# Attention output path: the 32x32 block transpose reads the PV bank in PSUM directly, without the ScalarE staging copy

A Trainium2 kernel in raw Bass, reviewed for correctness before it was run.

## The reference

~~~python
import numpy as np
import jax
import jax.numpy as jnp
def _softmax(x, axis=-1):
    return jax.nn.softmax(x, axis=axis)
def _gelu(x):
    return jax.nn.gelu(x, approximate=True)
def _silu(x):
    return jax.nn.silu(x)
def _sigmoid(x):
    return jax.nn.sigmoid(x)
def _layernorm(x, axis=-1, eps=1e-05):
    m = jnp.mean(x, axis=axis, keepdims=True)
    v = jnp.var(x, axis=axis, keepdims=True)
    return (x - m) / jnp.sqrt(v + eps)
def _scatter_add(tgt, idx, src, axis=0):
    return tgt.at[idx].add(src)
def _segment_sum(src, seg, n):
    return jax.ops.segment_sum(src, seg, n)
kernel_name = 'mk_audio_tower_d1_tok_audfeat512_r4_428c8b'
def setup_inputs(seed: int=0):
    np.random.seed(seed)
    _w = jnp.asarray
    def _rec_inputs():
        import jax
        import jax.numpy as jnp
        _rk = jax.random.key(seed)
        x = 7.22013e-05 + 1.00017 * jax.random.normal(jax.random.fold_in(_rk, 1), (16, 512, 128), jnp.float32)
        return x
    x = _rec_inputs()
    def _L0_tok_setup():
        import jax, jax.numpy as jnp
        import numpy as np
        PATCH_SIZES = [8, 16, 32]
        STRIDE_RATIO = 0.5
        CTX = 512
        NUM_FEATURES = 128
        D_MODEL = 128
        BATCH = 32
        def _n_patches(p):
            s = max(1, int(p * STRIDE_RATIO))
            return (CTX - p) // s + 1
        def _extract_patches(x, patch_size, stride):
            n = (x.shape[1] - patch_size) // stride + 1
            idx = jnp.arange(n)[:, None] * stride + jnp.arange(patch_size)[None, :]
            w = x[:, idx, :]
            return w.reshape(x.shape[0], n, patch_size * x.shape[2])
        def _forward(x, W0, b0, pos0, W1, b1, pos1, W2, b2, pos2, scale_emb):
            params = [(W0, b0, pos0), (W1, b1, pos1), (W2, b2, pos2)]
            outs = []
            for i, (p, (W, b, pos)) in enumerate(zip(PATCH_SIZES, params)):
                s = max(1, int(p * STRIDE_RATIO))
                pt = _extract_patches(x, p, s)
                y = jnp.einsum('bnk,dk->bnd', pt, W) + b
                n = pt.shape[1]
                y = y + pos[:, :n, :] + scale_emb[i]
                outs.append(y)
            return jnp.concatenate(outs, axis=1)
        key = jax.random.key(seed)
        ks = jax.random.split(key, 12)
        inp = {'x': jax.random.normal(ks[0], (BATCH, CTX, NUM_FEATURES), dtype=jnp.float32)}
        for i, p in enumerate(PATCH_SIZES):
            k_in = p * NUM_FEATURES
            n = _n_patches(p)
            inp[f'W{i}'] = jax.random.normal(ks[1 + 3 * i], (D_MODEL, k_in), dtype=jnp.float32) / np.sqrt(k_in)
            inp[f'b{i}'] = jax.random.normal(ks[2 + 3 * i], (D_MODEL,), dtype=jnp.float32) / np.sqrt(k_in)
            inp[f'pos{i}'] = 0.02 * jax.random.normal(ks[3 + 3 * i], (1, n, D_MODEL), dtype=jnp.float32)
        inp['scale_emb'] = jax.random.normal(ks[10], (len(PATCH_SIZES), D_MODEL), dtype=jnp.float32)
        return inp
    _L0_tok_all = _L0_tok_setup()
    _L0_tok_in = {k: v for k, v in _L0_tok_all.items() if k in ('W0', 'b0', 'pos0', 'W1', 'b1', 'pos1', 'W2', 'b2', 'pos2', 'scale_emb')}
    del _L0_tok_all
    def _L0_attn_setup():
        import jax, jax.numpy as jnp
        import numpy as np
        from math import sqrt
        key = jax.random.key(seed)
        k1, k2, k3, k4 = jax.random.split(key, 4)
        bs, N, D, H = (2, 1024, 128, 8)
        z = jax.random.normal(k1, (bs, N, D), dtype=jnp.float32)
        w_qkv = jax.random.normal(k2, (3 * D, D), dtype=jnp.float32) * (1.0 / sqrt(D))
        w_agg = jax.random.normal(k3, (D, D), dtype=jnp.float32) * (1.0 / sqrt(D))
        b_agg = jax.random.normal(k4, (D,), dtype=jnp.float32) * 0.01
        return {'z': z, 'w_qkv': w_qkv, 'w_agg': w_agg, 'b_agg': b_agg}
    _L0_attn_all = _L0_attn_setup()
    _L0_attn_in = {k: v for k, v in _L0_attn_all.items() if k in ('w_qkv', 'w_agg', 'b_agg')}
    del _L0_attn_all
    def _L0_ffn_setup():
        import jax, jax.numpy as jnp
        import numpy as np
        NUM_EXPERTS = 8
        TOP_K = 2
        key = jax.random.key(seed)
        k0, k1, k2, k3, k4 = jax.random.split(key, 5)
        sl, bs, hs, ffn = (512, 2, 128, 512)
        T = sl * bs
        x = jax.random.normal(k0, (sl, bs, hs), jnp.float32)
        expert_weights = jax.random.uniform(k1, (T, TOP_K), jnp.float32)
        expert_indices = jax.random.randint(k2, (T, TOP_K), 0, NUM_EXPERTS)
        w1 = jax.random.normal(k3, (NUM_EXPERTS, hs, ffn), jnp.float32) * hs ** (-0.5)
        w2 = jax.random.normal(k4, (NUM_EXPERTS, ffn, hs), jnp.float32) * ffn ** (-0.5)
        return dict(x=x, expert_weights=expert_weights, expert_indices=expert_indices, w1=w1, w2=w2)
    _L0_ffn_all = _L0_ffn_setup()
    _L0_ffn_in = {k: v for k, v in _L0_ffn_all.items() if k in ('expert_weights', 'expert_indices', 'w1', 'w2')}
    del _L0_ffn_all
    return {'x': x, 'L0_tok_W0': _L0_tok_in['W0'], 'L0_tok_b0': _L0_tok_in['b0'], 'L0_tok_pos0': _L0_tok_in['pos0'], 'L0_tok_W1': _L0_tok_in['W1'], 'L0_tok_b1': _L0_tok_in['b1'], 'L0_tok_pos1': _L0_tok_in['pos1'], 'L0_tok_W2': _L0_tok_in['W2'], 'L0_tok_b2': _L0_tok_in['b2'], 'L0_tok_pos2': _L0_tok_in['pos2'], 'L0_tok_scale_emb': _L0_tok_in['scale_emb'], 'L0_attn_w_qkv': _L0_attn_in['w_qkv'], 'L0_attn_w_agg': _L0_attn_in['w_agg'], 'L0_attn_b_agg': _L0_attn_in['b_agg'], 'L0_ffn_expert_weights': _L0_ffn_in['expert_weights'], 'L0_ffn_expert_indices': _L0_ffn_in['expert_indices'], 'L0_ffn_w1': _L0_ffn_in['w1'], 'L0_ffn_w2': _L0_ffn_in['w2']}
def reference(x, L0_tok_W0, L0_tok_b0, L0_tok_pos0, L0_tok_W1, L0_tok_b1, L0_tok_pos1, L0_tok_W2, L0_tok_b2, L0_tok_pos2, L0_tok_scale_emb, L0_attn_w_qkv, L0_attn_w_agg, L0_attn_b_agg, L0_ffn_expert_weights, L0_ffn_expert_indices, L0_ffn_w1, L0_ffn_w2):
    import jax
    import jax.numpy as jnp
    def _L0_tok_ref(x, W0, b0, pos0, W1, b1, pos1, W2, b2, pos2, scale_emb):
        import jax, jax.numpy as jnp
        import numpy as np
        PATCH_SIZES = [8, 16, 32]
        STRIDE_RATIO = 0.5
        CTX = 512
        NUM_FEATURES = 128
        D_MODEL = 128
        BATCH = 32
        def _n_patches(p):
            s = max(1, int(p * STRIDE_RATIO))
            return (CTX - p) // s + 1
        def _extract_patches(x, patch_size, stride):
            n = (x.shape[1] - patch_size) // stride + 1
            idx = jnp.arange(n)[:, None] * stride + jnp.arange(patch_size)[None, :]
            w = x[:, idx, :]
            return w.reshape(x.shape[0], n, patch_size * x.shape[2])
        def _forward(x, W0, b0, pos0, W1, b1, pos1, W2, b2, pos2, scale_emb):
            params = [(W0, b0, pos0), (W1, b1, pos1), (W2, b2, pos2)]
            outs = []
            for i, (p, (W, b, pos)) in enumerate(zip(PATCH_SIZES, params)):
                s = max(1, int(p * STRIDE_RATIO))
                pt = _extract_patches(x, p, s)
                y = jnp.einsum('bnk,dk->bnd', pt, W) + b
                n = pt.shape[1]
                y = y + pos[:, :n, :] + scale_emb[i]
                outs.append(y)
            return jnp.concatenate(outs, axis=1)
        return _forward(x, W0, b0, pos0, W1, b1, pos1, W2, b2, pos2, scale_emb)
    def _L0_attn_ref(z, w_qkv, w_agg, b_agg):
        import jax, jax.numpy as jnp
        import numpy as np
        from math import sqrt
        bs, N, D = z.shape
        H = 8
        Dh = D // H
        qkv = jnp.einsum('bnd,ed->bne', z, w_qkv).reshape(bs, N, 3, H, Dh)
        q, k, v = jnp.moveaxis(qkv, 2, 0)
        q = q.transpose(0, 2, 1, 3)
        k = k.transpose(0, 2, 1, 3)
        v = v.transpose(0, 2, 1, 3)
        scores = jnp.einsum('bhnd,bhmd->bhnm', q, k) / sqrt(Dh)
        attn = jax.nn.softmax(scores, axis=-1)
        sa = jnp.einsum('bhnm,bhmd->bhnd', attn, v)
        sa = sa.transpose(0, 2, 1, 3).reshape(bs, N, H * Dh)
        out = jnp.einsum('bnd,ed->bne', sa, w_agg) + b_agg
        return out
    def _L0_ffn_ref(x, expert_weights, expert_indices, w1, w2):
        import jax, jax.numpy as jnp
        import numpy as np
        NUM_EXPERTS = 8
        TOP_K = 2
        in_shape = x.shape
        hs = in_shape[-1]
        x_flat = x.reshape(-1, hs)
        T = x_flat.shape[0]
        flat_ids = expert_indices.reshape(-1)
        order = jnp.argsort(flat_ids)
        bin_ids = flat_ids[order]
        token_ids = order // TOP_K
        xg = x_flat[token_ids]
        y = jnp.zeros_like(xg)
        for e in range(NUM_EXPERTS):
            h = jax.nn.gelu(xg @ w1[e], approximate=False)
            y = jnp.where((bin_ids == e)[:, None], h @ w2[e], y)
        w = expert_weights.reshape(-1)[order][:, None]
        out = jnp.zeros((T, hs), x.dtype).at[token_ids].add(w * y)
        return out.reshape(in_shape)
    h = _L0_tok_ref(x, L0_tok_W0, L0_tok_b0, L0_tok_pos0, L0_tok_W1, L0_tok_b1, L0_tok_pos1, L0_tok_W2, L0_tok_b2, L0_tok_pos2, L0_tok_scale_emb)
    h = h + _L0_attn_ref(_layernorm(h, axis=-1), L0_attn_w_qkv, L0_attn_w_agg, L0_attn_b_agg)
    h = h + _L0_ffn_ref(_layernorm(h, axis=-1), L0_ffn_expert_weights, L0_ffn_expert_indices, L0_ffn_w1, L0_ffn_w2)
    return h
_drawn_inputs = setup_inputs
def setup_inputs(seed=0):
    import zlib
    import numpy as np
    out = dict(_drawn_inputs(seed))
    spreads = {}
    factors = {'L0_tok_b0': 3.687,
     'L0_tok_pos0': 6.07,
     'L0_tok_b1': 5.791,
     'L0_tok_pos1': 8.0,
     'L0_tok_b2': 8.0,
     'L0_tok_pos2': 8.0,
     'L0_attn_b_agg': 8.0}
    for name, (base, spread) in spreads.items():
        noise = np.random.default_rng([zlib.crc32(name.encode()), seed]).standard_normal(out[name].shape)
        drawn = base * np.exp(spread * noise) if base else spread * noise
        out[name] = jnp.asarray(drawn.astype(out[name].dtype))
    for name, factor in factors.items():
        out[name] = (out[name] * factor).astype(out[name].dtype)
    return out
~~~

## The kernel before

This version passed the check below.

Parts that the change does not touch are left out, as marked.

~~~python
from contextlib import ExitStack
import concourse.bass as bass
from concourse import mybir
F32 = mybir.dt.float32
F32R = mybir.dt.float32r
I32 = mybir.dt.int32
U32 = mybir.dt.uint32
ALU = mybir.AluOpType
ACT = mybir.ActivationFunctionType
AX_X = mybir.AxisListType.X
P = 128
BATCH, CTX = 16, 512
PATCHES = (8, 16, 32)
N_SCALE = tuple((CTX - p) // (p // 2) + 1 for p in PATCHES)
N_AT = (0, N_SCALE[0], N_SCALE[0] + N_SCALE[1])
N = sum(N_SCALE)
N0, N1 = P, N - P
TILE_N = (N0, N1)
NE = N + 1
NB = -(-N // 32)
TAPS = sum(PATCHES)
TAP_AT = (0, PATCHES[0], PATCHES[0] + PATCHES[1])
GROUP = 8
GROUPS = BATCH // GROUP
HEADS, DH = 8, 16
HALF = HEADS // 2
EPS = 1e-5
PHASES = 4
T_FFN, TOP_K, EXPERTS, FFN = 1024, 2, 8, 512
FC = FFN // P
N_TILES = T_FFN * TOP_K // P + EXPERTS - 1
FFN_B = -(-T_FFN // N)
FJ = 2 * FFN_B
COLS = FJ * TOP_K
def ffn_rows(b, t):
    return max(0, min(TILE_N[t], T_FFN - N * b - P * t))
FFN_TILES = [(b, t) for b in range(FFN_B) for t in range(2) if ffn_rows(b, t)]
def table(b, t):
    return FFN_B * t + b
ROW = 132
ID = P
E0 = 7
ROUND_TILES = (3, 3, 3, 3, 3, 3, 3, 2)
ROUNDS = len(ROUND_TILES)
ROUND = max(ROUND_TILES)
TILES_BEFORE = [sum(ROUND_TILES[:n]) for n in range(ROUNDS + 1)]
assert TILES_BEFORE[-1] == N_TILES
WT_PARTS = ((0, 4), (4, 8), (8, 16), (16, 24), (24, 32), (32, 40), (40, 48), (48, 56))
X_SUBS = (1, 1)
X_PARTS = tuple((g, 0, 128 * m, 128 * m + 128) for g in range(GROUPS) for m in range(4))
UNITS = tuple(u for g in range(GROUPS) for u in (
    (0, g, ((0, 63, 0, 8),)), (0, g, ((63, 64, 0, 8),)), (1, g, ((0, 63, 0, 8),)), (2, g, ((0, 31, 0, 8),))))
FIRST = 4
UNIT_AT = {0: 0, 1: 127, 2: 190}
PLAN = {-2: (0, 14, 0, 0, 0), -1: (2, 5, 0, 0, 3), 0: (0, 12, 2, 5, 5), 1: (0, 12, 2, 5, 5), 2: (4, 8, 2, 5, 5),
        3: (0, 14, 4, 7, 7), 4: (6, 8, 4, 7, 7), 5: (6, 8, 4, 7, 7)}
KEEP = {}
C_IDENT, C_TRI, C_ONES, C_IOTA = 0, P, 2 * P, 3 * P
C_THR = C_IOTA + COLS * EXPERTS
C_LT = C_THR + P
C_TILE = C_LT + 64
C_SGN = C_TILE + N_TILES * EXPERTS
C_LOW = C_SGN + 1
C_IDS = C_LOW + 1
C_SEL = C_IDS + COLS
C_END = C_SEL + 2 * P
# ... lines 67 to 71 left out
LEFT = [s for u in range(FIRST, len(UNITS)) for s in steps_of(u)]
# ... lines 73 to 84 left out
UNIT_ENDS = unit_ends()
# ... lines 86 to 96 left out
def build(nc, x0, x1, wt, pos, bias, wqkv, wagg, bagg, consts, ew, ei, w1, w2, z0, out):
    with ExitStack() as ctx:
        def sb(name, shape, dt=F32):
            return ctx.enter_context(nc.sbuf_tensor(name, shape, dt))
        def sem(name):
            return ctx.enter_context(nc.semaphore(name))
        x_of = (x0, x1)
        bias_sb = sb("bias_sb", [P, 6])
        comb = sb("comb", [P, N])
        wqkv_sb = sb("wqkv_sb", [P, 5, P])
        wagg_sb = sb("wagg_sb", [P, P])
        bagg_sb = sb("bagg_sb", [P, P])
        c_sb = sb("c_sb", [P, C_END])
        sel_r = sb("sel_r", [P, 2, P], F32R)
        ident_r = sb("ident_r", [P, P], F32R)
        hT = sb("hT", [P, GROUPS, GROUP, N])
        h_sb = sb("h_sb", [P, 2, P])
        hb = sb("hb", [P, 4, 2, P])
        stats = sb("stats", [P, 2, 6])
        mv = sb("mv", [P, 2, 2])
        var_eps = sb("var_eps", [P, 2])
        rstd = sb("rstd", [P, 2])
        eps_t = sb("eps_t", [P, 2])
        mhalf_t = sb("mhalf_t", [P, 2])
        z_sb = sb("z_sb", [P, 2, P])
        zT = sb("zT", [P, N])
        q_a = sb("q_a", [P, 2, 2, NE], F32R)
        k_hi = sb("k_hi", [P, 2, 2, NE], F32R)
        k_lo = sb("k_lo", [P, 2, 2, NE], F32R)
        v_aug = sb("v_aug", [P, 2, 2, HEADS, 32])
        nmax = sb("nmax", [P, 2, HALF, 32], F32R)
        nmaxT = sb("nmaxT", [P, NE], F32R)
        probs = sb("probs", [P, 2, HALF, 2, NE])
        o_raw = sb("o_raw", [P, 2, NB, 32])
        warm = sb("warm", [P, 1])
        o_tok = sb("o_tok", [P, 2, NB, 32])
        rden = sb("rden", [P, 2, NB])
        o_sb = sb("o_sb", [P, NB, 2, DH])
        o_T = sb("o_T", [P, NB * 32])
        h1 = sb("h1", [P, 2, 2, P])
        h1k = sb("h1k", [P, FFN_B, 2, P])
        ew_sb = sb("ew_sb", [P, FJ, TOP_K])
        idx_u = sb("idx_u", [P, N_TILES], U32)
        counts = sb("counts", [P, 2, COLS, EXPERTS])
        ei_sb = sb("ei_sb", [P, FJ, TOP_K], I32)
        ei_f = sb("ei_f", [P, COLS])
        onehot = sb("onehot", [P, COLS, EXPERTS])
        ahead = [sb(f"ahead{i}", [P, 16 + COLS, EXPERTS]) for i in range(2)]
        rank = sb("rank", [P, COLS, EXPERTS])
        cmp_t = sb("cmp_t", [P, EXPERTS, 16])
        tiles_e = sb("tiles_e", [P, EXPERTS])
        lt_t = sb("lt_t", [P, EXPERTS, EXPERTS])
        base_e = sb("base_e", [P, EXPERTS])
        end_e = sb("end_e", [P, EXPERTS])
        base_s = sb("base_s", [P, EXPERTS])
        slot_f = sb("slot_f", [P, COLS])
        slot_u = sb("slot_u", [P, COLS], U32)
        te_t = sb("te_t", [P, N_TILES, EXPERTS])
        te_f = sb("te_f", [P, N_TILES])
        te_i = sb("te_i", [P, N_TILES], I32)
        zero = sb("zero", [P, P])
        stats2 = sb("stats2", [P, 2, 6])
        mv2 = sb("mv2", [P, 2, 2])
        var_eps2 = sb("var_eps2", [P, 2])
# ... lines 161 to 164 left out
        with nc.sbuf_tensor("x_raw0", x_shape(0), F32) as x_raw0, \
                nc.sbuf_tensor("x_hi0", x_shape(0), F32R) as x_hi0, \
                nc.sbuf_tensor("x_raw1", x_shape(1), F32) as x_raw1, \
                nc.sbuf_tensor("x_hi1", x_shape(1), F32R) as x_hi1, \
                nc.sbuf_tensor("w_raw", [P, TAPS, P], F32) as w_raw, \
                nc.sbuf_tensor("w_hi", [P, TAPS, P], F32R) as w_hi:
            pass
        with nc.sbuf_tensor("x_lo0", x_shape(0), F32R) as x_lo0, \
                nc.sbuf_tensor("x_gap0", x_shape(0), F32), \
                nc.sbuf_tensor("x_lo1", x_shape(1), F32R) as x_lo1, \
                nc.sbuf_tensor("x_gap1", x_shape(1), F32), \
                nc.sbuf_tensor("w_lo", [P, TAPS, P], F32R) as w_lo:
# ... lines 177 to 185 left out
        g_sb = sb("g_sb", [P, FJ, TOP_K, P])
        s_ps = ctx.enter_context(nc.psum_tensor("s_ps", [P, 4, 512], F32))
        m_ps = ctx.enter_context(nc.psum_tensor("m_ps", [P, 3, 512], F32))
        e_ps = ctx.enter_context(nc.psum_tensor("e_ps", [P, 512], F32))
        z_dram = nc.dram_tensor("z_slots", (N_TILES * P, ROW), F32, kind="Internal").ap()
        y_dram = nc.dram_tensor("y_rows", (T_FFN * TOP_K + N_TILES * P, P), F32, kind="Internal").ap()
        ident = c_sb[:, C_IDENT:C_IDENT + P]
        consts_in, small_in = sem("consts_in"), sem("small_in")
        wqkv_in, agg_in = sem("wqkv_in"), sem("agg_in")
        idx_in, ew_in = sem("idx_in"), sem("ew_in")
        x_in = [sem(f"x_in{m}") for m in range(len(X_PARTS))]
        wt_in = [sem(f"wt_in{s}") for s in range(len(WT_PARTS))]
        w1_in, w2_in = sem("w1_in"), sem("w2_in")
        zero_set, z_cleared = sem("zero_set"), sem("z_cleared")
        pads_set, psum_set = sem("pads_set"), sem("psum_set")
        consts_r = sem("consts_r")
        comb_ready = sem("comb_ready")
        w_hi_ready, w_lo_ready = sem("w_hi_ready"), sem("w_lo_ready")
        x_hi_ready, x_lo_ready = sem("x_hi_ready"), sem("x_lo_ready")
        tok_done, hT_ready = sem("tok_done"), sem("hT_ready")
        h_turned, h_ready = sem("h_turned"), sem("h_ready")
        stats_ready, mv_ready = sem("stats_ready"), sem("mv_ready")
        eps_added, rstd_ready, hb_ready = sem("eps_added"), sem("rstd_ready"), sem("hb_ready")
        z_ready, z_turned, zT_ready = sem("z_ready"), sem("z_turned"), sem("zT_ready")
        q_done, k_done, v_done = sem("q_done"), sem("k_done"), sem("v_done")
        q_hi_ready, q_ready = sem("q_hi_ready"), sem("q_ready")
        k_hi_ready, k_ready, v_ready = sem("k_hi_ready"), sem("k_ready"), sem("v_ready")
        s1_done, max_ready = sem("s1_done"), sem("max_ready")
        max_placed, nmaxT_ready = sem("max_placed"), sem("nmaxT_ready")
        s2_done, probs_ready = sem("s2_done"), sem("probs_ready")
        pv_done, o_raw_ready, o_tok_ready = sem("pv_done"), sem("o_raw_ready"), sem("o_tok_ready")
        rden_ready, o_ready, oT_ready = sem("rden_ready"), sem("o_ready"), sem("oT_ready")
        agg_done, h1_ready = sem("agg_done"), sem("h1_ready")
        stored = [sem(f"stored{i}") for i in range(2)]
        route = sem("route")
        onehot_ready, counted, counts_ready, routed = (
            sem("onehot_ready"), sem("counted"), sem("counts_ready"), sem("routed"))
        stats2_ready, mv2_ready = sem("stats2_ready"), sem("mv2_ready")
        eps2_added, rstd2_ready, z2_ready = sem("eps2_added"), sem("rstd2_ready"), sem("z2_ready")
        z2_twice, idx_ready = sem("z2_twice"), sem("idx_ready")
        y_in = [sem(f"y_in{t}") for t in range(2)]
        scattered = [sem(f"scattered{i}") for i in range(2)]
        zs_in, zs_turned, zsT_ready = sem("zs_in"), sem("zs_turned"), sem("zsT_ready")
        w1_ready, hid_done, hidT_ready = sem("w1_ready"), sem("hid_done"), sem("hidT_ready")
        y_done, y_ready, y_out = sem("y_done"), sem("y_ready"), sem("y_out")
        combined, final_out = sem("combined"), sem("final_out")
        block = ctx.enter_context(nc.Block())
        @block.sync
        def _(sp):
            def load_wt(n):
                lo, hi = WT_PARTS[n]
                sp.dma_start(w_raw[:, lo:hi], wt[:, lo:hi]).then_inc(wt_in[n], 16)
            def load_x(m):
                g, sub, lo, hi = X_PARTS[m]
                ms = slice(lo // PHASES, hi // PHASES)
                sp.dma_start(x_raw[g][:, sub, :, ms], x_of[g][:, sub, :, ms]).then_inc(x_in[m], 16)
            load_wt(0)
            load_x(0)
            load_x(1)
            load_wt(1)
            load_x(2)
# ... lines 247 to 293 left out
                if n == -1:
                    for i in range(2):
                        sp.wait_ge(scattered[i], 16 * TOP_K * len([b for b, t in FFN_TILES if b % 2 == i]))
                    sp.wait_ge(tok_done, len(UNITS))
                    load_zs(0)
                if n == 0:
                    load_zs(1)
                if 0 <= n < ROUNDS - 2:
                    load_zs(n + 2)
                if c == BATCH:
                    load_y()
                    for t in range(2):
                        sp.wait_ge(combined, FFN_B * TOP_K * (t + 1))
                        sp.dma_start(out[0:FFN_B].rearrange("b n d -> n b d")[P * t:P * t + TILE_N[t]],
                                     h1k[0:TILE_N[t], :, t, :]).then_inc(final_out, 16)
                if c > FFN_B:
                    store_h1(c - 1)
            sp.wait_ge(final_out, 32)
            for i in range(2):
                sp.wait_ge(stored[i], 32 * len([b for b in range(FFN_B, BATCH) if b % 2 == i]))
        @block.gpsimd
        def _(pool):
            g = nc.gpsimd
            g.memset(zero[:], 0.0).then_inc(zero_set, 1)
            g.memset(eps_t[:], EPS)
            g.memset(mhalf_t[:], -0.5)
            for part in (q_a, k_hi, k_lo):
                g.memset(part[:, :, :, N:NE].bitcast(F32), 0.0)
            g.memset(nmax[:].bitcast(F32), 0.0)
            g.memset(z2[:], 0.0)
            g.memset(o_raw[:], 1.0)
            g.memset(v_aug[:], 0.0).then_inc(pads_set, 1)
            pool.wait_ge(pads_set, 1)
            g.memset(v_aug[:, :, :, :, DH:DH + 1], 1.0).then_inc(pads_set, 1)
            def stage1(b):
                if b == 0:
                    pool.wait_ge(agg_in, 32)
                pool.wait_ge(mv_ready, b * 2 + 2)
                g.tensor_tensor(var_eps[:], mv[:, :, 1], eps_t[:], ALU.add).then_inc(eps_added, 1)
                pool.wait_ge(eps_added, b + 1)
                g.tensor_tensor(rstd[:], var_eps[:], mhalf_t[:], ALU.pow).then_inc(rstd_ready, 1)
                pool.wait_ge(h_ready, b + 1)
                if b > 3:
                    pool.wait_ge(h1_ready, b - 3)
                g.tensor_tensor(hb[:, b % 4], h_sb[:], bagg_sb[:].unsqueeze(1).to_broadcast([P, 2, P]),
                                ALU.add).then_inc(hb_ready, 1)
            def ffn_rstd(b):
                pool.wait_ge(mv2_ready, 2 * b + 2)
                g.tensor_tensor(var_eps2[:], mv2[:, :, 1], eps_t[:], ALU.add).then_inc(eps2_added, 1)
                pool.wait_ge(eps2_added, b + 1)
                g.tensor_tensor(rstd2[:], var_eps2[:], mhalf_t[:], ALU.pow).then_inc(rstd2_ready, 1)
            def scatter(b):
                pool.wait_ge(z2_ready, 2 * b + 2)
                if b == 0:
                    pool.wait_ge(routed, 1)
                    pool.wait_ge(z_cleared, 16)
                z = z2[:, b % 2]
                g.tensor_copy(z[:, :, 1, 0:P], z[:, :, 0, 0:P]).then_inc(z2_twice, 1)
                ids = c_sb[:, C_IDS:C_IDS + COLS].rearrange("p (t b k) -> p t b k", t=2, k=TOP_K)
                g.tensor_copy(z[:, :, :, ID], ids[:, :, b, :]).then_inc(z2_twice, 1)
                pool.wait_ge(z2_twice, 2 * b + 2)
# ... lines 355 to 393 left out
        @block.scalar
        def _(act):
            s = nc.scalar
            def h_copy(b):
                act.wait_ge(h_turned, b + 1)
                if b:
                    act.wait_ge(hb_ready, b)
                    act.wait_ge(z_ready, 2 * b)
                s.copy(h_sb[:], m_ps[:, 1, 0:2 * P].rearrange("p (t d) -> p t d", t=2)).then_inc(h_ready, 1)
            def zT_copy(b):
                act.wait_ge(z_turned, b + 1)
                s.copy(zT[:], m_ps[:, 2, 0:N]).then_inc(zT_ready, 1)
            def q_high(b):
                act.wait_ge(q_done, b + 1)
                s.activation(q_a[:, b % 2, :, 0:N], m_ps[:, 0, 0:2 * N].rearrange("p (u n) -> p u n", u=2),
                             ACT.Copy, scale=c_sb[:, C_SGN:C_SGN + 1]).then_inc(q_hi_ready, 1)
            def k_high(b):
                act.wait_ge(k_done, b + 1)
                s.copy(k_hi[:, b % 2, :, 0:N],
                       m_ps[:, 1, 0:2 * N].rearrange("p (u n) -> p u n", u=2)).then_inc(k_hi_ready, 1)
            def nmaxT_copy(b):
                act.wait_ge(max_placed, b + 1)
                s.copy(nmaxT[:], m_ps[:, 2, 0:NE]).then_inc(nmaxT_ready, 1)
            def exps(b, blk):
                n = TILE_N[blk]
                act.wait_ge(s2_done, 2 * b + blk + 1)
                for f in range(2):
                    s.activation(probs[0:n, blk, 2 * f:2 * f + 2].rearrange("p t u n -> p t (u n)"),
                                 s_ps[0:n, 2 * f:2 * f + 2, 0:2 * NE], ACT.Exp,
                                 scale=DH ** -0.5).then_inc(probs_ready, 1)
            def o_raw_copy(b):
                act.wait_ge(pv_done, b + 1)
                if b:
                    act.wait_ge(o_tok_ready, b)
                s.copy(o_raw[:].rearrange("p r j i -> p r (j i)")[:, :, 0:N],
                       m_ps[:, 0, 0:2 * N].rearrange("p (r n) -> p r n", r=2)).then_inc(o_raw_ready, 1)
            def gelu(n, i):
                if not (0 <= n < ROUNDS and i < ROUND_TILES[n]):
                    return
                act.wait_ge(hid_done, TILES_BEFORE[n] + i + 1)
                s.activation(hidT[:, i].rearrange("p c s -> p (c s)"), e_ps[:] if i % 2 else m_ps[:, 1, :],
                             ACT.Gelu).then_inc(hidT_ready, 1)
            def load_table(func):
                s.activation(warm[:], c_sb[:, C_SGN:C_SGN + 1], func)
            def hi_w(n):
                lo, hi = WT_PARTS[n]
                act.wait_ge(wt_in[n], 16)
                s.copy(w_hi[:, lo:hi], w_raw[:, lo:hi]).then_inc(w_hi_ready, 1)
            def hi_x(m):
                g, sub, lo, hi = X_PARTS[m]
                act.wait_ge(x_in[m], 16)
                ms = slice(lo // PHASES, hi // PHASES)
                s.copy(x_hi[g][:, sub, :, ms], x_raw[g][:, sub, :, ms]).then_inc(x_hi_ready, 1)
            def counts_copy():
                act.wait_ge(counted, 2)
                s.copy(counts[:].rearrange("p a c e -> p (a c e)"),
                       e_ps[:, 0:2 * COLS * EXPERTS]).then_inc(counts_ready, 1)
            hi_w(0)
            hi_x(0)
            hi_x(1)
            hi_w(1)
            hi_x(2)
            hi_x(3)
            hi_w(2)
            hi_w(3)
            hi_w(4)
            hi_w(5)
            hi_w(6)
            hi_w(7)
            counts_copy()
            hi_x(4)
            hi_x(5)
            hi_x(6)
            hi_x(7)
            act.wait_ge(consts_in, 16)
            load_table(ACT.Exp)
            act.wait_ge(pads_set, 1)
            for c in range(-2, BATCH + 1):
                n = c - E0
                experts = 0 <= n < ROUNDS
                if 0 <= c + 1 < BATCH:
                    zT_copy(c + 1)
                if experts:
                    load_table(ACT.Gelu)
                gelu(n, 0)
                if c - 1 >= 0:
                    o_raw_copy(c - 1)
                gelu(n, 1)
                gelu(n, 2)
                if 0 <= c + 1 < BATCH:
                    q_high(c + 1)
                gelu(n, 3)
                if c + 2 < BATCH:
                    h_copy(c + 2)
                if experts:
                    load_table(ACT.Exp)
                if 0 <= c < BATCH:
                    nmaxT_copy(c)
                    exps(c, 0)
                if 0 <= c + 1 < BATCH:
                    k_high(c + 1)
                if 0 <= c < BATCH:
                    exps(c, 1)
        @block.vector
        def _(dve):
            v = nc.vector
            v.memset(m_ps[:], 0.0).then_inc(psum_set, 1)
            def hT_evac(u):
                scale, g, pieces = UNITS[u]
                bank = s_ps[:, u] if u < FIRST else e_ps
                dve.wait_ge(tok_done, u + 1)
                at = 0
                for i, (first, n, b0, nb) in enumerate(pieces):
                    a = UNIT_AT[scale] + first
                    size = GROUP // X_SUBS[g]
                    subs = max(1, nb // size)
                    ps = bank[:, at:at + n * nb].rearrange("p (s n b) -> p s b n", s=subs, n=n)
                    at += n * nb
                    ins = v.tensor_tensor(
# ... lines 513 to 585 left out
                for t in range(2):
                    v.bn_aggr(mv[:, t, :], stats[:, t, :]).then_inc(mv_ready, 1)
            def ln_z(b):
                dve.wait_ge(rstd_ready, b + 1)
                for t in range(2):
                    v.tensor_scalar(z_sb[:, t, :], h_sb[:, t, :], mv[:, t, 0:1], rstd[:, t:t + 1],
                                    ALU.subtract, ALU.mult).then_inc(z_ready, 1)
            def q_low(b):
                dve.wait_ge(q_hi_ready, b + 1)
                v.scalar_tensor_tensor(out=q_a[:, b % 2, :, 0:N],
                                       in0=m_ps[:, 0, 0:2 * N].rearrange("p (u n) -> p u n", u=2),
                                       scalar=c_sb[:, C_LOW:C_LOW + 1], in1=q_a[:, b % 2, :, 0:N].bitcast(F32),
                                       op0=ALU.mult, op1=ALU.add).then_inc(q_ready, 1)
            def k_low(b):
                dve.wait_ge(k_hi_ready, b + 1)
                v.tensor_tensor(k_lo[:, b % 2, :, 0:N], m_ps[:, 1, 0:2 * N].rearrange("p (u n) -> p u n", u=2),
                                k_hi[:, b % 2, :, 0:N].bitcast(F32), ALU.subtract).then_inc(k_ready, 1)
            def v_copy(b):
                dve.wait_ge(v_done, b + 1)
                if b < 2:
                    dve.wait_ge(pads_set, 2)
                v.tensor_copy(v_aug[:, b % 2, :, :, 0:DH],
                              m_ps[:, 0, 0:2 * P].rearrange("p (t h d) -> p t h d", t=2, h=HEADS)).then_inc(v_ready, 1)
            def maxima(b, blk):
                n = TILE_N[blk]
                dve.wait_ge(s1_done, 2 * b + blk + 1)
                for f in range(2):
                    src = s_ps[0:n, 2 * f:2 * f + 2, 0:2 * NE].rearrange("p t (u n) -> p t u n", u=2)[:, :, :, 0:N]
                    v.tensor_reduce(nmax[0:n, blk, 2 * f:2 * f + 2, 0:2], src, AX_X, ALU.max,
                                    negate=True).then_inc(max_ready, 1)
            def norm(b):
                dve.wait_ge(o_raw_ready, b + 1)
                v.transpose(o_tok[:].rearrange("p r j i -> p (r j i)"),
                            o_raw[:].rearrange("p r j i -> p (r j i)")).then_inc(o_tok_ready, 1)
                dve.wait_ge(o_tok_ready, b + 1)
                v.reciprocal(rden[:], o_tok[:, :, :, DH]).then_inc(rden_ready, 1)
                dve.wait_ge(rden_ready, b + 1)
                v.tensor_tensor(o_sb[:].rearrange("p j r d -> p r j d"), o_tok[:, :, :, 0:DH],
                                rden[:].unsqueeze(3).to_broadcast([P, 2, NB, DH]), ALU.mult).then_inc(o_ready, 1)
                dve.wait_ge(o_ready, b + 1)
                if b:
                    dve.wait_ge(agg_done, b)
                v.transpose(o_T[:], o_sb[:].rearrange("p j r d -> p (j r d)")).then_inc(oT_ready, 1)
            def residual(b):
                dve.wait_ge(agg_done, b + 1)
                dve.wait_ge(hb_ready, b + 1)
                if b < FFN_B:
                    dst = h1k[:, b]
                else:
                    dst = h1[:, b % 2]
                    if b - 2 >= FFN_B:
                        dve.wait_ge(stored[b % 2], 32 * ((b - FFN_B) // 2))
                v.tensor_tensor(dst, m_ps[:, 2, 0:2 * P].rearrange("p (t d) -> p t d", t=2),
                                hb[:, b % 4], ALU.add).then_inc(h1_ready, 1)
            def ffn_stats(b):
                dve.wait_ge(h1_ready, b + 1)
                for t in range(2):
                    v.bn_stats(stats2[:, t, :], h1k[:, b, t, :]).then_inc(stats2_ready, 1)
                dve.wait_ge(stats2_ready, 2 * b + 2)
                for t in range(2):
                    v.bn_aggr(mv2[:, t, :], stats2[:, t, :]).then_inc(mv2_ready, 1)
            def ffn_z(b):
                dve.wait_ge(rstd2_ready, b + 1)
                if b >= 2:
# ... lines 650 to 683 left out
            lo_x(2)
            lo_x(3)
            lo_w(2)
            lo_w(3)
            prepare_comb()
            hT_evac(0)
            lo_w(4)
            lo_w(5)
            prepare_consts()
            route_onehot()
            lo_w(6)
            lo_w(7)
            hT_evac(1)
            hT_evac(2)
            route_ahead()
            route_tiles()
            route_slots()
            lo_x(4)
            lo_x(5)
            hT_evac(3)
            for c in range(-2, BATCH + 1):
                n = c - E0
                if 0 <= c < BATCH:
                    maxima(c, 0)
                if (c - 1, 1) in UNIT_ENDS:
                    hT_evac(UNIT_ENDS[(c - 1, 1)])
                if 0 <= c - 2 < FFN_B:
                    ffn_z(c - 2)
                if n == 0:
                    zsT_evac(0)
                y_evac(n - 1)
                if 0 <= c < BATCH:
                    maxima(c, 1)
                if (c, 0) in UNIT_ENDS:
                    hT_evac(UNIT_ENDS[(c, 0)])
                if c == BATCH:
                    combine(0)
                if c - 1 >= 0:
                    norm(c - 1)
                if n >= 0:
                    zsT_evac(n + 1)
                if 0 <= c + 1 < BATCH:
                    q_low(c + 1)
                if c + 2 < BATCH:
                    ln_stats(c + 2)
                if 0 <= c + 1 < BATCH:
                    k_low(c + 1)
                if c + 2 < BATCH:
                    ln_z(c + 2)
                if c == -1:
                    lo_x(6)
                    lo_x(7)
                if 0 <= c + 1 < BATCH:
                    v_copy(c + 1)
                if c - 1 >= 0:
                    residual(c - 1)
                if 0 <= c - 1 < FFN_B:
                    ffn_stats(c - 1)
                if c == BATCH:
                    combine(1)
        @block.tensor
        def _(pe):
            def tok(u, k, i, c):
# ... lines 747 to 754 left out
                at = sum(piece_cols(p) for p in pieces[:i])
                bank = s_ps[:, u] if u < FIRST else e_ps
                ms = slice(m0, m0 + (n - 1) * step + 1, step)
                if subs == 1:
                    dst = bank[:, at:at + n * nb].rearrange("p (n b) -> p n b", n=n)
                    src = x_part[:, s0, c % PHASES, ms, :]
                else:
                    dst = bank[:, at:at + n * nb].rearrange("p (s n b) -> p s n b", s=subs, n=n)
                    src = x_part[:, s0:s0 + subs, c % PHASES, ms, :]
                mm = pe.matmul(dst, w_part[:, t, :], src,
# ... lines 765 to 779 left out
                if much:
                    pe.wait_ge(done, count)
                for _ in range(much):
                    pe.matmul(e_ps[:, 0:P], zero[:], zero[:], start=True, stop=True)
            left = list(LEFT)
            def tok_some(much):
                for _ in range(much):
                    u, k, i, c = left.pop(0)
                    if c == 0:
                        tok_waits(u, k, i)
                    tok(u, k, i, c)
            def h_turn(b):
                pe.wait_ge(hT_ready, units_for(b))
                if b >= 2:
                    pe.wait_ge(k_ready, b - 1)
                n = b - 2 - E0
                if 0 <= n < ROUNDS:
                    pe.wait_ge(hidT_ready, TILES_BEFORE[n] + (ROUND_TILES[n] - 1) // 2 * 2 + 1)
                h = hT[:, b // GROUP, b % GROUP]
                pe.transpose(m_ps[:, 1, 0:P], h[:, 0:N0], ident)
                pe.transpose(m_ps[0:N1, 1, P:2 * P], h[:, N0:N], ident).then_inc(h_turned, 1)
            def z_turn(b):
                pe.wait_ge(z_ready, b * 2 + 2)
                if b >= 3:
                    pe.wait_ge(h1_ready, b - 2)
                pe.transpose(m_ps[:, 2, 0:N0], z_sb[:, 0, :], ident)
                pe.transpose(m_ps[:, 2, N0:N], z_sb[0:N1, 1, :], ident[0:N1, 0:N1]).then_inc(z_turned, 1)
            def project_q(b):
                pe.wait_ge(zT_ready, b + 1)
                if b >= 2:
                    pe.wait_ge(o_raw_ready, b - 1)
                for u in range(2):
                    mm = pe.matmul(m_ps[:, 0, u * N:(u + 1) * N], wqkv_sb[:, u, :], zT[:], start=True, stop=True)
                mm.then_inc(q_done, 1)
            def project_k(b):
                if b + 1 < BATCH:
                    pe.wait_ge(h_ready, b + 2)
                else:
                    pe.wait_ge(hidT_ready, N_TILES - 1)
                for u in range(2):
                    mm = pe.matmul(m_ps[:, 1, u * N:(u + 1) * N], wqkv_sb[:, 2 + u, :], zT[:], start=True, stop=True)
                mm.then_inc(k_done, 1)
            def project_v(b):
                pe.wait_ge(q_ready, b + 1)
                pe.matmul(m_ps[:, 0, 0:P], zT[:, 0:N0], wqkv_sb[:, 4, :], start=True, stop=True)
                pe.matmul(m_ps[0:N1, 0, P:2 * P], zT[:, N0:N], wqkv_sb[:, 4, :], start=True,
                          stop=True).then_inc(v_done, 1)
            def four(dst, a, b, blk, u, start, stop):
                n = TILE_N[blk]
                for t in range(HALF):
                    rs = slice(32 * t, 32 * t + 32)
                    mm = pe.matmul(dst[0:n, t, u * NE:(u + 1) * NE], a[rs, u, P * blk:P * blk + n],
                                   b[rs, u, :], start=start, stop=stop)
                return mm
            def s1(b, blk):
                if blk == 0:
                    pe.wait_ge(q_ready, b + 1)
                    pe.wait_ge(k_ready, b + 1)
                    if b:
                        pe.wait_ge(probs_ready, 4 * b)
                    else:
# ... lines 841 to 849 left out
            def place_max(b):
# ... lines 851 to 853 left out
                else:
                    pe.wait_ge(h1_ready, b - 1)
                for blk in range(2):
                    n = TILE_N[blk]
                    w = P if blk == 0 else NE - P
                    mm = pe.matmul(m_ps[:, 2, P * blk:P * blk + w], nmax[0:n, blk].rearrange("p t r -> p (t r)"),
                                   ident_r[0:n, 0:w], start=True, stop=True)
                mm.then_inc(max_placed, 1)
            def s2_products(b, blk):
                q, kh, kl = q_a[:, b % 2], k_hi[:, b % 2], k_lo[:, b % 2]
                if blk == 0:
                    pe.wait_ge(max_ready, 4 * b + 4)
                else:
                    pe.wait_ge(probs_ready, 4 * b + 2)
                for u in range(2):
                    four(s_ps, kh, q, blk, u, u == 0, False)
                    four(s_ps, kl, q, blk, u, False, False)
            def s2_maxima(b, blk):
                n = TILE_N[blk]
                pe.wait_ge(nmaxT_ready, b + 1)
                for u in range(2):
                    for t in range(HALF):
                        rs = slice(32 * t, 32 * t + 32)
                        mm = pe.matmul(s_ps[0:n, t, u * NE:(u + 1) * NE], sel_r[rs, u, 0:n], nmaxT[rs, :],
                                       start=False, stop=(u == 1))
                mm.then_inc(s2_done, 1)
            def pv(b):
                pe.wait_ge(probs_ready, b * 4 + 4)
                pe.wait_ge(v_ready, min(b + 2, BATCH))
                for r in range(2):
                    bank = m_ps[:, 0, r * N:(r + 1) * N]
                    for blk in range(2):
                        n = TILE_N[blk]
                        for t in range(HALF):
                            mm = pe.matmul(bank[32 * t:32 * t + 32, :], v_aug[0:n, b % 2, blk, HALF * r + t, :],
                                           probs[0:n, blk, t, r, 0:N], start=(blk == 0), stop=(blk == 1))
                mm.then_inc(pv_done, 1)
            def aggregate(b):
                pe.wait_ge(oT_ready, b + 1)
                if b + 1 < BATCH:
                    pe.wait_ge(nmaxT_ready, b + 2)
                else:
                    pe.wait_ge(h1_ready, b)
                pe.matmul(m_ps[:, 2, 0:P], o_T[:, 0:N0], wagg_sb[:], start=True, stop=True)
                pe.matmul(m_ps[0:N1, 2, P:2 * P], o_T[:, N0:N], wagg_sb[:], start=True,
                          stop=True).then_inc(agg_done, 1)
            def zs_turn(n):
                if not 0 <= n < ROUNDS:
                    return
                pe.wait_ge(zs_in, 16 * (n + 1))
                if n:
                    pe.wait_ge(hidT_ready, TILES_BEFORE[n])
                else:
                    pe.wait_ge(hT_ready, len(UNITS))
                    pe.wait_ge(w2_in, 16)
                for i in range(ROUND_TILES[n]):
                    mm = pe.transpose(e_ps[:, i * P:(i + 1) * P], zs[:, i, 0:P], ident)
                mm.then_inc(zs_turned, 1)
            def hidden(n, i):
                if not (0 <= n < ROUNDS and i < ROUND_TILES[n]):
                    return
# ... lines 915 to 923 left out
                for c in range(FC):
                    mm = pe.matmul((e_ps if i % 2 else m_ps[:, 1])[:, c * P:(c + 1) * P],
                                   w1_now[:, i, c * P:(c + 1) * P], zsT[:, i, :], start=True, stop=True)
                mm.then_inc(hid_done, 1)
# ... lines 928 to 1018 left out
def constants(np):
# ... lines 1020 to 1023 left out
    c[:, C_IOTA:C_IOTA + COLS * EXPERTS] = np.tile(np.arange(EXPERTS), COLS)
    c[:, C_THR:C_THR + P] = np.tile(np.arange(16) * P, EXPERTS)
# ... lines 1026 to 1048 left out
def kernel(**inputs):
# ... lines 1050 to 1076 left out
    aps = [nc.dram_tensor(k, v.shape, mybir.dt.from_np(v.dtype), kind="ExternalInput").ap() for k, v in arrays.items()]
    out = nc.dram_tensor("out", (BATCH, N, P), F32, kind="ExternalOutput").ap()
# ... lines 1079 to 1082 left out
~~~

## The change

The change drops `o_raw`, the SBUF copy of the attention output, along with its ScalarE copy and semaphore. `pv` now lays its two halves in bank 0 of `m_ps` at a pitch of `NB * 32` columns. One VectorE transpose, `turn`, can then read the bank as whole 32-column blocks straight into `o_tok`. `turn` sits early in the vector loop so that the bank is released to `project_q` soon, and ScalarE has one copy less per batch.

~~~diff
--- before.py
+++ after.py
@@ -126,9 +126,8 @@
         v_aug = sb("v_aug", [P, 2, 2, HEADS, 32])
         nmax = sb("nmax", [P, 2, HALF, 32], F32R)
         nmaxT = sb("nmaxT", [P, NE], F32R)
         probs = sb("probs", [P, 2, HALF, 2, NE])
-        o_raw = sb("o_raw", [P, 2, NB, 32])
         warm = sb("warm", [P, 1])
         o_tok = sb("o_tok", [P, 2, NB, 32])
         rden = sb("rden", [P, 2, NB])
         o_sb = sb("o_sb", [P, NB, 2, DH])
@@ -212,9 +211,9 @@
         k_hi_ready, k_ready, v_ready = sem("k_hi_ready"), sem("k_ready"), sem("v_ready")
         s1_done, max_ready = sem("s1_done"), sem("max_ready")
         max_placed, nmaxT_ready = sem("max_placed"), sem("nmaxT_ready")
         s2_done, probs_ready = sem("s2_done"), sem("probs_ready")
-        pv_done, o_raw_ready, o_tok_ready = sem("pv_done"), sem("o_raw_ready"), sem("o_tok_ready")
+        pv_done, o_tok_ready = sem("pv_done"), sem("o_tok_ready")
         rden_ready, o_ready, oT_ready = sem("rden_ready"), sem("o_ready"), sem("oT_ready")
         agg_done, h1_ready = sem("agg_done"), sem("h1_ready")
         stored = [sem(f"stored{i}") for i in range(2)]
         route = sem("route")
@@ -320,9 +319,8 @@
             for part in (q_a, k_hi, k_lo):
                 g.memset(part[:, :, :, N:NE].bitcast(F32), 0.0)
             g.memset(nmax[:].bitcast(F32), 0.0)
             g.memset(z2[:], 0.0)
-            g.memset(o_raw[:], 1.0)
             g.memset(v_aug[:], 0.0).then_inc(pads_set, 1)
             pool.wait_ge(pads_set, 1)
             g.memset(v_aug[:, :, :, :, DH:DH + 1], 1.0).then_inc(pads_set, 1)
             def stage1(b):
@@ -420,14 +418,8 @@
                 for f in range(2):
                     s.activation(probs[0:n, blk, 2 * f:2 * f + 2].rearrange("p t u n -> p t (u n)"),
                                  s_ps[0:n, 2 * f:2 * f + 2, 0:2 * NE], ACT.Exp,
                                  scale=DH ** -0.5).then_inc(probs_ready, 1)
-            def o_raw_copy(b):
-                act.wait_ge(pv_done, b + 1)
-                if b:
-                    act.wait_ge(o_tok_ready, b)
-                s.copy(o_raw[:].rearrange("p r j i -> p r (j i)")[:, :, 0:N],
-                       m_ps[:, 0, 0:2 * N].rearrange("p (r n) -> p r n", r=2)).then_inc(o_raw_ready, 1)
             def gelu(n, i):
                 if not (0 <= n < ROUNDS and i < ROUND_TILES[n]):
                     return
                 act.wait_ge(hid_done, TILES_BEFORE[n] + i + 1)
@@ -475,10 +467,8 @@
                     zT_copy(c + 1)
                 if experts:
                     load_table(ACT.Gelu)
                 gelu(n, 0)
-                if c - 1 >= 0:
-                    o_raw_copy(c - 1)
                 gelu(n, 1)
                 gelu(n, 2)
                 if 0 <= c + 1 < BATCH:
                     q_high(c + 1)
@@ -612,12 +602,13 @@
                 for f in range(2):
                     src = s_ps[0:n, 2 * f:2 * f + 2, 0:2 * NE].rearrange("p t (u n) -> p t u n", u=2)[:, :, :, 0:N]
                     v.tensor_reduce(nmax[0:n, blk, 2 * f:2 * f + 2, 0:2], src, AX_X, ALU.max,
                                     negate=True).then_inc(max_ready, 1)
+            def turn(b):
+                dve.wait_ge(pv_done, b + 1)
+                v.transpose(o_tok[:].rearrange("p r j i -> p (r j i)"),
+                            m_ps[:, 0, 0:2 * NB * 32]).then_inc(o_tok_ready, 1)
             def norm(b):
-                dve.wait_ge(o_raw_ready, b + 1)
-                v.transpose(o_tok[:].rearrange("p r j i -> p (r j i)"),
-                            o_raw[:].rearrange("p r j i -> p (r j i)")).then_inc(o_tok_ready, 1)
                 dve.wait_ge(o_tok_ready, b + 1)
                 v.reciprocal(rden[:], o_tok[:, :, :, DH]).then_inc(rden_ready, 1)
                 dve.wait_ge(rden_ready, b + 1)
                 v.tensor_tensor(o_sb[:].rearrange("p j r d -> p r j d"), o_tok[:, :, :, 0:DH],
@@ -710,8 +701,10 @@
                 if 0 <= c - 2 < FFN_B:
                     ffn_z(c - 2)
                 if n == 0:
                     zsT_evac(0)
+                if c - 1 >= 0:
+                    turn(c - 1)
                 y_evac(n - 1)
                 if 0 <= c < BATCH:
                     maxima(c, 1)
                 if (c, 0) in UNIT_ENDS:
@@ -806,9 +799,9 @@
                 pe.transpose(m_ps[:, 2, N0:N], z_sb[0:N1, 1, :], ident[0:N1, 0:N1]).then_inc(z_turned, 1)
             def project_q(b):
                 pe.wait_ge(zT_ready, b + 1)
                 if b >= 2:
-                    pe.wait_ge(o_raw_ready, b - 1)
+                    pe.wait_ge(o_tok_ready, b - 1)
                 for u in range(2):
                     mm = pe.matmul(m_ps[:, 0, u * N:(u + 1) * N], wqkv_sb[:, u, :], zT[:], start=True, stop=True)
                 mm.then_inc(q_done, 1)
             def project_k(b):
@@ -880,9 +873,9 @@
             def pv(b):
                 pe.wait_ge(probs_ready, b * 4 + 4)
                 pe.wait_ge(v_ready, min(b + 2, BATCH))
                 for r in range(2):
-                    bank = m_ps[:, 0, r * N:(r + 1) * N]
+                    bank = m_ps[:, 0, r * NB * 32:r * NB * 32 + N]
                     for blk in range(2):
                         n = TILE_N[blk]
                         for t in range(HALF):
                             mm = pe.matmul(bank[32 * t:32 * t + 32, :], v_aug[0:n, b % 2, blk, HALF * r + t, :],
~~~

## The check

The check is the build for the chip, then a run in the instruction-level simulator with its race detector on. The run must end, and the outputs must be finite and agree with the reference within bounds. The ways it can end:

A. it passes
B. a data race: two accesses to the same memory (SBUF, PSUM or DRAM) that nothing orders, a PSUM bank conflict among them
C. a semaphore race: a wait that different increments can meet, or an increment or clear that is not ordered with a wait and can change what the wait sees
D. deadlock or hang: instructions wait on each other for ever, whether the build finds the cycle, the simulator stops, or the run times out
E. NaN or inf turns up in an output or on the way
F. wrong values: finite, but they differ from the reference by more than the check allows
G. a read of memory that was never written or still holds another tile's data, or an access out of bounds
H. the build refuses the kernel: no space, an operand or instruction that the hardware rules do not allow, or a check of the builder such as low-precision accumulation
I. the chip stops the program with an error

## The review, before the run

Sizes: N = 127 + 63 + 31 = 221, NB = 7 and NB*32 = 224. `pv` writes columns 0..220 and 224..444 of bank 0. `turn` reads `m_ps[:, 0, 0:2 * NB * 32]`, which is columns 0..447. So six columns that `pv` never writes are read: 221..223 and 445..447.

**Pad columns (least trusted).** Before, the pads came from `g.memset(o_raw[:], 1.0)`, so their reciprocal was 1. Now they hold whatever bank 0 holds.
- Columns 221..223 were last written by `project_q(b+1)` (u = 1 starts at column 221) and, on partitions 0..92, by `project_v(b+1)` (columns 128..255). They are stale but finite, and almost surely nonzero.
- Columns 445..447 lie past `project_q` (ends at 441), `project_v` (ends at 255) and `pv` (ends at 444). No visible instruction touches them except `v.memset(m_ps[:], 0.0)`. They are therefore written, so this is no uninitialised read, but they are exactly 0.0. A `start` matmul does not alter them: the Trainium skill's PSUM page says `first_mm` clears bits, not data.

After the transpose, `o_tok[32t+29..32t+31, 1, 6, :]` is all zero. `norm` runs `v.reciprocal(rden[:], o_tok[:, :, :, DH])` over all partitions and blocks. At t = 0..3 that gives 12 values of 1/0 = inf in `rden[:, 1, 6]`. The following `tensor_tensor` multiplies 0 by inf and writes NaN into `o_sb[:, 6, 1, :]` on the same partitions. This happens first in `norm(0)`, at c = 1, and again in every batch.

The second transpose puts these in `o_T` columns 221..223, while `aggregate` reads only `o_T[:, 0:N0]` and `o_T[:, N0:N]`, up to 220. The outputs stay finite. What decides is whether the simulator objects to a non-finite intermediate. The old fill value of 1.0, where 0.0 would have served as plain initialisation, suggests the reciprocal of the pads had to be finite.

**Bank 0 reuse.** `project_q(b)` waits `o_tok_ready >= b - 1`. `turn` increments once per batch, so that count means `turn(b-2)` is done. `pv(15)` has no `project_q(16)` ahead of it. It is still ordered after `turn(14)` through `norm(14)`, `oT_ready` and `aggregate(14)`, and also through `maxima(15, 1)` and `max_ready`. Safe.

**`probs` reuse.** ScalarE no longer waits on `pv_done`. `exps(c, 0)` waits `s2_done`. `s2_products(c, 0)` waits `max_ready >= 4c + 4`. `maxima(c, 1)` follows `turn(c-1)` on VectorE, and that waited `pv_done >= c`. Safe.

**`o_tok` reuse.** `norm(b-1)` waits `o_ready` after its last read of `o_tok`, before `turn(b)`. `norm(b)` waits `o_tok_ready >= b + 1`. Safe.

**`v_aug`, `q_a`.** `v_copy` and `q_high` for batch b come after `turn(b-2)`, which waited for `pv(b-2)`. Safe.

**Deadlock.** `turn(c-1)` now blocks VectorE ahead of `y_evac(n-1)`, `maxima(c, 1)` and a unit evacuation. This hangs only if PE places `pv(c-1)` behind something that needs one of those. The PE loop is not shown. The old ScalarE order (`gelu(n, 0)`, copy, `gelu(n, 1)`) and the new placement both suggest `pv` comes early. A small risk remains.

**Bank conflicts.** ScalarE's read of bank 0 (`q_high`) follows `project_q`, which waits for `turn`. No overlap found.

**Shapes and rules.** Input and output of the transpose are both [128, 448] fp32. VectorE may read PSUM. 445 and 448 fit the 512-column bank. The accumulation groups still finish r = 0 before r = 1 starts, so the clearing of bits does no harm. Removing `o_raw` frees 1792 bytes per partition.

**Numerics.** The used columns keep their values; only the pads differ.

Chances: A 22%, B 4%, C 1%, D 6%, E 61%, F 2%, G 2%, H 2%, I 0%.
Forecast: E.

## The result

The version produced NaN or inf.

~~~text
NonfiniteError: rden has 192 nonfinite elements, 0.6696428571428571%
~~~

## The repair

A later version passed the same check. Against the failing version:

~~~diff
--- before.py
+++ after.py
@@ -121,19 +121,19 @@
         z_sb = sb("z_sb", [P, 2, P])
         zT = sb("zT", [P, N])
         q_a = sb("q_a", [P, 2, 2, NE], F32R)
         k_hi = sb("k_hi", [P, 2, 2, NE], F32R)
         k_lo = sb("k_lo", [P, 2, 2, NE], F32R)
         v_aug = sb("v_aug", [P, 2, 2, HEADS, 32])
         nmax = sb("nmax", [P, 2, HALF, 32], F32R)
         nmaxT = sb("nmaxT", [P, NE], F32R)
         probs = sb("probs", [P, 2, HALF, 2, NE])
-        warm = sb("warm", [P, 1])
+        warm = {ACT.Exp: sb("warm_exp", [P, 1]), ACT.Gelu: sb("warm_gelu", [P, 1])}
         o_tok = sb("o_tok", [P, 2, NB, 32])
         rden = sb("rden", [P, 2, NB])
         o_sb = sb("o_sb", [P, NB, 2, DH])
         o_T = sb("o_T", [P, NB * 32])
         h1 = sb("h1", [P, 2, 2, P])
         h1k = sb("h1k", [P, FFN_B, 2, P])
         ew_sb = sb("ew_sb", [P, FJ, TOP_K])
         idx_u = sb("idx_u", [P, N_TILES], U32)
         counts = sb("counts", [P, 2, COLS, EXPERTS])
@@ -420,19 +420,19 @@
                                  s_ps[0:n, 2 * f:2 * f + 2, 0:2 * NE], ACT.Exp,
                                  scale=DH ** -0.5).then_inc(probs_ready, 1)
             def gelu(n, i):
                 if not (0 <= n < ROUNDS and i < ROUND_TILES[n]):
                     return
                 act.wait_ge(hid_done, TILES_BEFORE[n] + i + 1)
                 s.activation(hidT[:, i].rearrange("p c s -> p (c s)"), e_ps[:] if i % 2 else m_ps[:, 1, :],
                              ACT.Gelu).then_inc(hidT_ready, 1)
             def load_table(func):
-                s.activation(warm[:], c_sb[:, C_SGN:C_SGN + 1], func)
+                s.activation(warm[func][:], c_sb[:, C_SGN:C_SGN + 1], func)
             def hi_w(n):
                 lo, hi = WT_PARTS[n]
                 act.wait_ge(wt_in[n], 16)
                 s.copy(w_hi[:, lo:hi], w_raw[:, lo:hi]).then_inc(w_hi_ready, 1)
             def hi_x(m):
                 g, sub, lo, hi = X_PARTS[m]
                 act.wait_ge(x_in[m], 16)
                 ms = slice(lo // PHASES, hi // PHASES)
                 s.copy(x_hi[g][:, sub, :, ms], x_raw[g][:, sub, :, ms]).then_inc(x_hi_ready, 1)
@@ -481,19 +481,19 @@
                     nmaxT_copy(c)
                     exps(c, 0)
                 if 0 <= c + 1 < BATCH:
                     k_high(c + 1)
                 if 0 <= c < BATCH:
                     exps(c, 1)
         @block.vector
         def _(dve):
             v = nc.vector
-            v.memset(m_ps[:], 0.0).then_inc(psum_set, 1)
+            v.memset(m_ps[:], 1.0).then_inc(psum_set, 1)
             def hT_evac(u):
                 scale, g, pieces = UNITS[u]
                 bank = s_ps[:, u] if u < FIRST else e_ps
                 dve.wait_ge(tok_done, u + 1)
                 at = 0
                 for i, (first, n, b0, nb) in enumerate(pieces):
                     a = UNIT_AT[scale] + first
                     size = GROUP // X_SUBS[g]
                     subs = max(1, nb // size)
~~~

## Which parts matter

Each of these was run through the same check:

- only the part of the repair at lines 429 to 429 (from `s.activation(warm[:], c_sb[:, C_SGN:C_SGN + 1], func)`) of the failing version: was refused by the build ("ValueError: Slice must be None, int, slice, DynSlice, or RuntimeValue /   line 1072, in kernel: build(nc, *aps, out) /   line 392, in build: @block.scalar")
- only the part of the repair at lines 490 to 490 (from `v.memset(m_ps[:], 0.0).then_inc(psum_set, 1)`) of the failing version: failed with a data race ("RaceCondition: Single-core race (core 0) / WRITE(warm) without proper synchronization with prior op WRITE(warm) which is Activation instruction #186, but this WRITE is only synchronized with Activation instructions through #185. / Prior Instruction I-1210 : ACT Activation out=[dt.float32@warm_set:[[1, 128], [1, 1]]] in=[dt.float32@c_sb_set+920:[[1198, 128], [1, 1]], 0, 1, 0] func=ActivationFunctionType.Gelu ")
- the repair without its part at lines 130 to 130 (from `warm = sb("warm", [P, 1])`) of the failing version: was refused by the build ("ValueError: Slice must be None, int, slice, DynSlice, or RuntimeValue /   line 1072, in kernel: build(nc, *aps, out) /   line 392, in build: @block.scalar")
- the repair without its part at lines 490 to 490 (from `v.memset(m_ps[:], 0.0).then_inc(psum_set, 1)`) of the failing version: produced NaN or inf, as before

## Why

The fault is a pad whose initial value changed from 1.0 to 0.0 and which feeds a reciprocal.

`pv` now writes columns 0..220 and 224..444 of bank 0 of `m_ps`. `turn` reads `m_ps[:, 0, 0:2 * NB * 32]`, columns 0..447. No visible instruction writes columns 445..447 except `v.memset(m_ps[:], 0.0)`: `project_q` ends at 441, `project_v` at 255 and `pv` at 444. A `start` matmul in that bank does not alter them, since it clears status bits and not data.

These three columns are positions 29..31 of the last 32-column block. After the 32x32 transpose they become `o_tok[32t+29..32t+31, 1, 6, :]` for t = 0..3, all zero. `v.reciprocal(rden[:], o_tok[:, :, :, DH])` then yields 3 × 4 = 12 infinities among the 128 × 14 = 1792 elements of `rden`.

12/1792 is 0.66964 %, the printed percentage. The printed 192 is 16 × 12, and 16 × 1792 = 28672 gives the same ratio. `norm` reads `rden` through `to_broadcast([P, 2, NB, DH])` with DH = 16, so a count over that one read fits, but the message does not say so. The old code was safe because `g.memset(o_raw[:], 1.0)` filled these pads.

In the repair, `v.memset(m_ps[:], 1.0)` removes the NaN/inf: without that line the failure returns. It is a cure for columns 445..447, which now stay 1.0. Columns 221..223 still hold finite leftovers from `project_q` or `project_v`. They are nonzero by data and not by construction.

The `warm` lines have nothing to do with the infinity. They remove a second fault of the same change, which the run with only line 490 uncovered as a race on `warm`. Counting ScalarE instructions (not waits) from 1:

- 16 `hi_` copies, `counts_copy` and one table load make 18.
- c = -2 and c = -1 add 1 and 4, giving 23.
- c = 0..6 add 9 each, giving 86.
- c = 7..13 add 14 each, giving 184.

At c = 14, #185 is `zT_copy(15)` and #186 is `load_table(ACT.Gelu)`. The next write of `warm` is that trip's `load_table(ACT.Exp)`. Between them `gelu(7, 0)` and `gelu(7, 1)` wait for `hid_done`, whose producer is partly left out, and `q_high(15)` waits for `project_q(15)`, which waits for `zT_ready`, raised by #185. By the message, the cover ends at #185.

Formerly `project_q(15)` also waited `o_raw_ready >= 14`, raised by `o_raw_copy(13)`, which came after the Gelu load in ScalarE order. Now it waits for `o_tok_ready`, a VectorE event. In trips c = 7..13, `h_copy(c + 2)` still gives an order, because `h_turn` waits on `hidT_ready`. At c = 14 there is no `h_copy`.

One target per function removes the shared bytes without ordering the two loads. Lines 130 and 429 belong together; line 429 without 130 is refused by the build. Not settled: why the failing version reported the infinity and not this race.

## On a chip

By the code, neither fault should harm the output. In `o_T` the NaN made from the infinities stand only in columns 221..223, past the last column that `aggregate` reads, and no shown line reads `warm`. No chip run is shown, so this rests on the code alone.

## The review in hindsight

The forecast was right. The step that decided it was listing the last writer of each pad column separately. Columns 445..447 came out as "exactly 0.0", and the twelve reciprocals it derived in `rden` match the percentage in the message.

It has one real flaw. It gave a race 4% and closed ScalarE with "ScalarE no longer waits on `pv_done`", checking `probs`, `q_a` and bank 0 but not `warm`. The removed copy also raised `o_raw_ready`, and a wait on that increment, by the race detector's account, covered the ScalarE instructions before it too. The diff shows `project_q` trading `o_raw_ready` for `o_tok_ready`. Asking which ScalarE writes had relied on the old semaphore leads to the two `load_table` writes of `warm` at c = 14, where `h_copy` is no longer run.

## What to carry to other kernels

When a staging buffer is removed, list every element the consumer reads that the producer does not write, and find its last writer and value. A pad initialised to zero is written memory, yet a reciprocal that reads it gives inf, which, once a further instruction reads it as in `norm`, fails a finiteness check on intermediate values even if the result is later discarded.

When an instruction that raises a semaphore is deleted, check what its increment ordered besides its own data, down to scratch writes by the same engine. Do this in the last trips of the loop too, where other waits drop out.
